# A change to a kernel

A Trainium2 kernel in raw Bass for eight cores. Each change is traced through the code before it is run; then its result is given, and at the end why.

## The inputs

From the reference program:

~~~python
kernel_name = 'mk_prb_d1_jaxref_4096_321ca8'
def setup_inputs(seed: int = 0):
    np.random.seed(seed)
    _w = jnp.asarray
    def _L0_attn_setup():
        import jax, jax.numpy as jnp
        import numpy as np
        H = 4096
        NH = 32
        QR = 1536
        KVR = 512
        RD = 64
        ND = 128
        VD = 128
        QK = RD + ND
        EPS = 1e-06
        THETA = 10000.0
        B, S = (2, 1024)
        def rmsnorm(x, w):
            norm = jnp.sqrt(jnp.sum(x * x, axis=-1, keepdims=True)) * x.shape[-1] ** (-0.5)
            return x / (norm + EPS) * w
        def rope_cos_sin(seq_len):
            inv_freq = 1.0 / THETA ** (jnp.arange(0, RD, 2, dtype=jnp.float32) / RD)
            t = jnp.arange(seq_len, dtype=jnp.float32)
            freqs = jnp.outer(t, inv_freq)
            emb = jnp.concatenate([freqs, freqs], -1)
            return (jnp.cos(emb), jnpp_cos_sin_dummy() if False else jnp.sin(emb))
        def rotate_half(x):
            x1, x2 = jnp.split(x, 2, axis=-1)
            return jnp.concatenate([-x2, x1], axis=-1)
        key = jax.random.key(seed)
        ks = jax.random.split(key, 8)
        sc = 0.02
        return {'hidden_states': jax.random.normal(ks[0], (B, S, H), jnp.float32), 'w_qa': jax.random.normal(ks[1], (H, QR), jnp.float32) * sc, 'g_qa': jnp.ones((QR,), jnp.float32), 'w_qb': jax.random.normal(ks[2], (QR, NH * QK), jnp.float32) * sc, 'w_kva': jax.random.normal(ks[3], (H, KVR + RD), jnp.float32) * sc, 'g_kva': jnp.ones((KVR,), jnp.float32), 'w_kvb': jax.random.normal(ks[4], (KVR, NH * (ND + VD)), jnp.float32) * sc, 'w_o': jax.random.normal(ks[5], (NH * VD, H), jnp.float32) * sc}
    _L0_attn_in = _L0_attn_setup()
    def _L0_ffn_setup():
        import jax, jax.numpy as jnp
        import numpy as np
        OUT, IN, RANK = (4096, 4096, 1024)
        B, T = (4, 4096)
        key = jax.random.key(seed)
        kx, ku, ks, kv = jax.random.split(key, 4)
        x = jax.random.normal(kx, (B, T, IN), dtype=jnp.float32)
        U = jax.random.normal(ku, (OUT, RANK), dtype=jnp.float32) / np.sqrt(OUT)
        S = jax.random.uniform(ks, (RANK,), dtype=jnp.float32, minval=0.1, maxval=10.0)
        S = jnp.sort(S)[::-1]
        V = jax.random.normal(kv, (IN, RANK), dtype=jnp.float32) / np.sqrt(IN)
        return {'x': x, 'U': U, 'S': S, 'V': V}
    _L0_ffn_in = _L0_ffn_setup()
    _d = {
        "L0_attn_hidden_states": _L0_attn_in["hidden_states"],
        "L0_attn_w_qa": _L0_attn_in["w_qa"],
        "L0_attn_g_qa": _L0_attn_in["g_qa"],
        "L0_attn_w_qb": _L0_attn_in["w_qb"],
        "L0_attn_w_kva": _L0_attn_in["w_kva"],
        "L0_attn_g_kva": _L0_attn_in["g_kva"],
        "L0_attn_w_kvb": _L0_attn_in["w_kvb"],
        "L0_attn_w_o": _L0_attn_in["w_o"],
        "L0_ffn_U": _L0_ffn_in["U"],
        "L0_ffn_S": _L0_ffn_in["S"],
        "L0_ffn_V": _L0_ffn_in["V"],
    }
    _x0 = _d["L0_attn_hidden_states"]
    _d["L0_attn_hidden_states"] = jax.random.normal(jax.random.fold_in(jax.random.key(seed), 1), (2, 4096, 4096), dtype=_x0.dtype)
    del _x0
    return _d
~~~

## The kernel

This version passes the check below. Parts that the changes do not touch are left out, as marked.

~~~python
import math
import numpy as np
from contextlib import ExitStack
import concourse.bass as bass
import concourse.mybir as mybir
from concourse.bass_utils import run_bass_kernel_spmd
F32 = mybir.dt.float32
BF16 = mybir.dt.bfloat16
AF = mybir.ActivationFunctionType
ALU = mybir.AluOpType
AX = mybir.AxisListType
D, QR, KVR, NH, RANK = 4096, 1536, 512, 32, 1024
TO, TB = 1024, 4096
RD, ND, VD = 64, 128, 128
DC, QRC, KVC, RC = D // 128, QR // 128, KVR // 128, RANK // 128
TSB, TSO, NQC, KS, NJ = TB // 128, TO // 128, TO // 512, TB // 128, D // 512
KVW, HW, KW = KVR + RD, ND + RD, ND + VD
EPS_LN, EPS_RMS = 1e-5, 1e-6
SCALE = (ND + RD) ** (-0.5)
NW = QRC + RC
NB, BT = TB // 256, 256
NSLOT = 5
KVH = 290
KVP = 2 * KVH
T0 = TSB - TSO
def build_program():
    nc = bass.Bass("TRN2", target_bir_lowering=False)
    def din(name, shape):
        return nc.dram_tensor(name, list(shape), F32, kind="ExternalInput").ap()
    xb = din("xb", (NB, 128, DC * BT))
    x = din("x", (TO, D))
    wcols = din("wcols", (NW, 128, DC * 128))
    g_qa = din("g_qa", (QR,))
    w_qb = din("w_qb", (QR, NH * HW))
    w_kva = din("w_kva", (128, DC * KVW))
    g_kva = din("g_kva", (KVR,))
    w_kvb = din("w_kvb", (KVR, NH * KW))
    w_o = din("w_o", (NJ, 128, NH * 512))
    uT_in = din("uT", (NJ, 128, RC * 512))
    Sv = din("Sv", (RANK,))
    tabs = din("tabs", (NB, 128, 256))
    ident = din("ident", (128, 128))
    perm2 = din("perm2", (128, 128))
# ... lines 44 to 46 left out
    out = nc.dram_tensor("out", [TO, D], F32, kind="ExternalOutput").ap()
    oT_st = nc.dram_tensor("oT_st", [NH, 128, TO], BF16, kind="Internal").ap()
    with ExitStack() as top:
        E = top.enter_context
        def sem(name):
            return E(nc.semaphore(name))
        def at(name, shape, dt, kb):
            return nc.alloc_sbuf_tensor_at(name, shape, dt, offset=16512 + int(kb * 1024))
# ... lines 55 to 67 left out
        NCONST = len(const_vals) + 6
        k_cnT = at("k_cnT", [128, KVC * TB], BF16, 2.53125)
# ... lines 70 to 87 left out
        X = at("X", [128, NSLOT * DC * BT], BF16, 90.53125)
        tab = at("tab", [128, NB * 256], BF16, 170.53125)
        wcol = [at(f"wcol{i}", [128, DC * 128], BF16, (178.53125, 186.53125, 154.53125, 162.53125)[i])
                for i in range(4)]
        mrB = at("mrB", [128, 2 * TO], F32, 194.53125)
        g_kvaB = at("g_kvaB", [128, KVR], F32, 202.53125)
        cwB = at("cwB", [128, KVP], F32, 204.53125)
        knopeT = [at("knopeT0", [128, TB], BF16, 154.53125), at("knopeT1", [128, TB], BF16, 90.53125)]
        V1h = [at("V1h0", [128, TB], BF16, 162.53125), at("V1h1", [128, TB], BF16, 98.53125)]
        PT = [at(f"PT{i}", [128, 1024], BF16, 106.53125 + 2 * i) for i in range(4)]
        qnopeT = [at(f"qnopeT{i}", [128, TO], BF16, 114.53125 + 2 * i) for i in range(2)]
        qropeM = [at(f"qropeM{i}", [65, TO], BF16, 118.53125 + 2 * i) for i in range(2)]
        qr = at("qr", [128, TO], BF16, 122.53125)
        qcos = at("qcos", [128, TO], BF16, 124.53125)
        qsin = at("qsin", [128, TO], BF16, 126.53125)
# ... lines 103 to 108 left out
        lnl = at("lnl", [128, 512], F32, 147.53125)
        rl = at("rl", [128, 512], F32, 149.53125)
        kdiag = at("kdiag", [128, 128], BF16, 151.53125)
        kmax = at("kmax", [128, 1], F32, 151.78125)
        wqn = [at(f"wqn{i}", [128, QRC * ND], BF16, 170.53125 + 8 * i) for i in range(2)]
        wqr = [at(f"wqr{i}", [128, QRC * 128], BF16, 173.53125 + 8 * i) for i in range(2)]
        wkvb = [at(f"wkvb{i}", [128, KVC * KW], BF16, 176.53125 + 8 * i) for i in range(2)]
        oTs = [at(f"oTs{i}", [128, TO], BF16, 194.53125 + 2 * i) for i in range(2)]
        oTq = at("oTq", [128, 12 * TO], BF16, 46.53125)
        oTk = at("oTk", [128, 16 * TO], BF16, 2.53125)
        oTc = at("oTc", [128, 2 * TO], BF16, 34.53125)
        wo_buf = [at("wo0", [128, NH * 512], BF16, 154.53125), at("wo1", [128, NH * 512], BF16, 90.53125)]
        uT = [at("uT0", [128, RC * 512], BF16, 186.53125), at("uT1", [128, RC * 512], BF16, 122.53125)]
        xres = [at(f"xres{i}", [128, 512], F32, 130.53125 + 2 * i) for i in range(2)]
        stage = [at(f"stage{i}", [128, 512], F32, 134.53125 + 2 * i) for i in range(2)]
        s_ps = [E(nc.psum_tensor(f"sps{i}", [128, 1024], F32)) for i in range(2)]
        av_ps = [E(nc.psum_tensor(f"avps{i}", [128, 512], F32)) for i in range(2)]
        f_ps = [E(nc.psum_tensor(f"fps{i}", [128, 512], F32)) for i in range(2)]
# ... lines 127 to 140 left out
        d_cq = sem("d_cq")
        t_q, s_sq, v_raw, t_ssq = sem("t_q"), sem("s_sq"), sem("v_raw"), sem("t_ssq")
        s_rt, v_ra, v_re, v_ri, v_rB = sem("s_rt"), sem("v_ra"), sem("v_re"), sem("v_ri"), sem("v_rB")
        t_h, v_h = sem("t_h"), sem("v_h")
        d_wqn = [sem(f"d_wqn{i}") for i in range(2)]
        d_wqr = [sem(f"d_wqr{i}") for i in range(2)]
        d_wkv = [sem(f"d_wkv{i}") for i in range(2)]
        t_k, s_k, s_ksq, t_ks = sem("t_k"), sem("s_k"), sem("s_ksq"), sem("t_ks")
        v_kx, v_kd, t_kb, v_kg = sem("v_kx"), sem("v_kd"), sem("t_kb"), sem("v_kg")
        t_qn, v_qn, s_qsn = sem("t_qn"), sem("v_qn"), sem("s_qsn")
        t_qr, v_qr, s_qsr, v_qc = sem("t_qr"), sem("v_qr"), sem("s_qsr"), sem("v_qc")
        t_pm, v_pm, v_rot = sem("t_pm"), sem("v_pm"), sem("v_rot")
        d_qra, d_qrb = sem("d_qra"), sem("d_qrb")
        t_qq, v_row = sem("t_qq"), sem("v_row")
        t_v, s_v = sem("t_v"), sem("s_v")
        t_s, s_exp, t_av, v_add = sem("t_s"), sem("s_exp"), sem("t_av"), sem("v_add")
# ... lines 157 to 160 left out
        d_wo0 = [sem(f"d_wo0_{i}") for i in range(4)]
        d_u = [sem(f"d_u{i}") for i in range(2)]
        d_xr = [sem(f"d_xr{i}") for i in range(2)]
        d_out = [sem(f"d_out{i}") for i in range(2)]
        t_out, v_out = sem("t_out"), sem("v_out")
        NST = 32
        def adds_done(g):
            return 15 * (g // 16) + max(g % 16, 1)
        def pairs(t):
            return t // 2 + 1
        QUNITS = [(0, 0), (1, 0), (2, 0), (0, 1), (1, 1), (2, 1)]
        QUNITS += [(c, hf) for c in range(3, QRC) for hf in range(NQC)]
        NQU = len(QUNITS)
        def chunk_done(e, i):
            if i < QRC:
                e.wait_ge(t_q, QUNITS.index((i, 1)) + 1)
            else:
                e.wait_ge(t_h, 2 * (i - QRC) + 2)
        def xslot(b):
            return (3 + b) % NSLOT
        def block_landed(e, b):
            e.wait_ge(d_x[xslot(b)], 32 * math.ceil(b / NSLOT))
        Xv = X[:].rearrange("p (s c n) -> p s c n", s=NSLOT, c=DC)
        def heads_stored(e, n):
            e.wait_ge(d_os[0], 16 * (n // 2))
            e.wait_ge(d_os[1], 16 * (n // 2))
        def store(e, n):
            j, tc, pb = n // TSO, n % TSO, n % 2
            e.wait_ge(v_out, n + 1)
            e.dma_start(out=out[tc * 128:(tc + 1) * 128, j * 512:(j + 1) * 512], in_=stage[pb][:]
                        ).then_inc(d_out[pb], 16)
        def sync_program(e):
            e.dma_start(out=ident_f32[:], in_=ident[:, :]).then_inc(d_c32, 16)
            e.dma_start(out=g_kvaB[:], in_=g_kva[None, :].broadcast_to((128, KVR))).then_inc(d_c32, 16)
            e.dma_start(out=g_qaT[:], in_=g_qa.rearrange("(c p) -> p c", p=128),
                        allow_slow_non_contiguous=True).then_inc(d_c32, 16)
            e.dma_start(out=SvT[:], in_=Sv.rearrange("(c p) -> p c", p=128),
                        allow_slow_non_contiguous=True).then_inc(d_c32, 16)
            for h in range(-1, NH):
                t = h + 1
                if h >= 1 and h % 2 == 0:
                    e.wait_ge(t_s, h * NST)
                    e.dma_start(out=qropeM[1][0:64, :], in_=qrot[64:128, :]).then_inc(d_qrb, 16)
                if h == 0:
# ... lines 205 to 208 left out
                if t < NH and t % 2 == 0:
                    e.wait_ge(v_rot, pairs(t))
                    if h >= 1:
                        e.wait_ge(t_s, h * NST)
                    e.dma_start(out=qropeM[0][0:64, :], in_=qrot[0:64, :]).then_inc(d_qra, 16)
                if h == NH - 2:
                    e.wait_ge(t_qn, NH * 2)
                    for k in range(3):
                        heads_stored(e, 4 * k + 4)
                        e.dma_start(out=oTq[:, 4 * k * TO:(4 * k + 4) * TO].rearrange("p (c n) -> p c n", c=4),
                                    in_=oT_st[4 * k:4 * k + 4, :, :].rearrange("c p n -> p c n")).then_inc(d_ot[k], 16)
            e.wait_ge(t_v, NH * 8)
            for k in range(3, 7):
                heads_stored(e, 4 * k + 4)
                e.dma_start(out=oTk[:, (4 * k - 12) * TO:(4 * k - 8) * TO].rearrange("p (c n) -> p c n", c=4),
                            in_=oT_st[4 * k:4 * k + 4, :, :].rearrange("c p n -> p c n")).then_inc(d_ot[k], 16)
            e.wait_ge(v_rot, NH // 2)
            heads_stored(e, 30)
# ... lines 227 to 242 left out
        def gpsimd_program(e):
# ... lines 244 to 260 left out
                    e.wait_ge(t_kv, 2 * (b - NSLOT) + 2)
                e.dma_start(out=Xv[:, s, :, :], in_=xb[b, :, :].rearrange("p (c n) -> p c n", c=DC)
                            ).then_inc(d_x[s], 16)
                e.dma_start(out=tab[:, b * 256:b * 256 + 256], in_=tabs[b, :, :]).then_inc(d_x[s], 16)
            def attention_weights(t):
                wb = t % 2
                e.dma_start(out=wkvb[wb][:].rearrange("p (c m) -> p c m", c=KVC),
                            in_=w_kvb[:, t * KW:(t + 1) * KW].rearrange("(c p) m -> p c m", p=128)
                            ).then_inc(d_wkv[wb], 16)
                e.dma_start(out=wqn[wb][:].rearrange("p (c m) -> p c m", c=QRC),
                            in_=w_qb[:, t * HW:t * HW + ND].rearrange("(c p) m -> p c m", p=128)
                            ).then_inc(d_wqn[wb], 16)
            def rotary_weights(k):
                for v in range(2):
                    e.dma_start(out=wqr[k % 2][:].rearrange("p (c m) -> p c m", c=QRC)[:, :, v * 64:v * 64 + 64],
                                in_=w_qb[:, (2 * k + v) * HW + ND:(2 * k + v) * HW + HW].rearrange("(c p) m -> p c m", p=128)
                                ).then_inc(d_wqr[k % 2], 16)
            for i in range(NW):
                if i == 2:
                    e.wait_ge(t_kv, 24)
                if i >= 4:
                    chunk_done(e, i - 4)
                e.dma_start(out=wcol[i % 4][:], in_=wcols[i, :, :]).then_inc(d_wcol[i % 4], 16)
                if i == 8:
                    e.wait_ge(v_kro, TSB)
                    attention_weights(0)
                    rotary_weights(0)
                if i == 18:
                    e.wait_ge(t_ssq, NQU)
                    e.dma_start(out=cosQ[:], in_=cosq[:, :]).then_inc(d_cq, 16)
                    e.dma_start(out=sinQ[:], in_=sinq[:, :]).then_inc(d_cq, 16)
            for t in range(1, NH):
                if t == 1:
                    chunk_done(e, 16)
                else:
                    e.wait_ge(t_v, (t - 1) * 8)
                attention_weights(t)
                if t % 2 == 0:
                    k = t // 2
                    if k >= 2:
                        e.wait_ge(t_qr, (k - 1) * 2)
                    rotary_weights(k)
            e.dma_start(out=uT[0][:], in_=uT_in[0, :, :]).then_inc(d_u[0], 16)
            e.wait_ge(t_v, NH * 8)
            e.wait_ge(t_av, (NH - 1) * NST)
            for k in range(4):
                c = slice(8 * k * 512, (8 * k + 8) * 512)
                e.dma_start(out=wo_buf[0][:, c], in_=w_o[0, :, c]).then_inc(d_wo0[k], 16)
            for j in range(1, NJ):
                wb = j % 2
                if j == 1:
                    e.wait_ge(t_av, NH * NST)
                    e.wait_ge(v_ls, 2 * NH)
                else:
                    e.wait_ge(t_out, (j - 1) * TSO)
                e.dma_start(out=wo_buf[wb][:], in_=w_o[j, :, :]).then_inc(d_wo[wb], 16)
                e.dma_start(out=uT[wb][:], in_=uT_in[j, :, :]).then_inc(d_u[wb], 16)
        def vector_program(e):
            e.memset(ropeP[64:65, :], 1.0).then_inc(v_const, 1)
# ... lines 320 to 327 left out
            def chain(it):
                S = 16 * (it % 2)
# ... lines 330 to 384 left out
            def centre(k, part):
                e.wait_ge(s_krp, T0 + 2 * k + 2)
                c = slice(part * DC // 2, (part + 1) * DC // 2)
                e.tensor_tensor(Xv[:, k, c, :], Xv[:, k, c, :],
                                mrB[:, k * BT:(k + 1) * BT][:, None, :].broadcast_to((128, DC // 2, BT)),
                                ALU.add).then_inc(v_cen, 1)
# ... lines 391 to 423 left out
            def rms(hf):
                c = slice(hf * 512, hf * 512 + 512)
                dev = mrB[:, TO + hf * 512:TO + hf * 512 + 512]
                e.wait_ge(s_rt, hf + 1)
                e.tensor_tensor(rstdB[:, c], rstdB[:, c], dev, ALU.mult).then_inc(v_ra, 1)
                e.wait_ge(v_ra, hf + 1)
                e.tensor_scalar(rstdB[:, c], rstdB[:, c], EPS_RMS, None, ALU.add).then_inc(v_re, 1)
                e.wait_ge(v_re, hf + 1)
                e.reciprocal(rstdB[:, c], rstdB[:, c]).then_inc(v_ri, 1)
                e.wait_ge(v_ri, hf + 1)
                e.tensor_tensor(rstdB[:, c], rstdB[:, c], dev, ALU.mult).then_inc(v_rB, 1)
# ... lines 435 to 459 left out
            def head_out(f):
                h, qc = f // 2, f % 2
                e.wait_ge(s_rl, f + 1)
                e.wait_ge(t_av, (f + 1) * 16)
                if qc == 0 and h >= 2:
                    e.wait_ge(d_os[h % 2], 16 * (h // 2))
                e.tensor_tensor(oTs[h % 2][:, qc * 512:qc * 512 + 512], av_ps[qc][:], rl[:], ALU.mult
                                ).then_inc(v_o, 1)
            for h in range(-1, NH):
                t = h + 1
                for i in range(NST):
# ... lines 471 to 474 left out
                    if t < NH:
# ... lines 476 to 502 left out
                        if t % 2 == 0:
# ... lines 504 to 508 left out
                            if i == 22 or i == 24:
                                n = (i - 22) // 2
                                c = slice(n * 512, n * 512 + 512)
                                e.wait_ge(t_pm, t + n + 1)
                                e.tensor_tensor(qsin[:, c], av_ps[0][:], sinQ[:, c], ALU.mult).then_inc(v_pm, 1)
                            if i == 25:
                                e.wait_ge(v_pm, t + 2)
# ... lines 516 to 520 left out
                        if i == 26 or i == 28:
# ... lines 522 to 524 left out
                            if n == 0 and h >= 1:
                                e.wait_ge(t_s, h * NST)
                            e.tensor_scalar(qropeM[t % 2][64:65, n * 512:n * 512 + 512], av_ps[0][64:65, :], -0.5,
                                            grow[64:65, 10:11], ALU.mult, ALU.add).then_inc(v_row, 1)
# ... lines 529 to 539 left out
        def scalar_program(e):
            e.wait_ge(v_const, NCONST)
            def keys_out(it):
                t = (it + 8) % TSB
                e.wait_ge(t_kcn, it + 1)
                e.activation(k_cnT[:].rearrange("p (c n) -> p c n", c=KVC)[:, :, t * 128:(t + 1) * 128],
                             kcn_ps[:].rearrange("p (c n) -> p c n", c=KVC), AF.Identity).then_inc(s_kct, 1)
                e.wait_ge(t_krp, it + 1)
                i = e.activation(ropeP[0:64, t * 128:(t + 1) * 128], krp_ps[0:64, 0:128], AF.Identity)
                if it >= T0:
                    i = e.activation(mrB[:].rearrange("p (b n) -> p b n", b=2)[:, :, t * 128:(t + 1) * 128],
                                     krp_ps[:, 128:384].rearrange("p (b n) -> p b n", b=2), AF.Identity)
                i.then_inc(s_krp, 1)
            for it in range(TSB):
                S = 16 * (it % 2)
# ... lines 555 to 573 left out
            def recip(f):
                e.wait_ge(t_l, f + 1)
                if f >= 1:
                    e.wait_ge(s_rl, f)
                e.activation(lnl[:], f_ps[f % 2 == 0][:], AF.Ln).then_inc(s_ln, 1)
                e.wait_ge(s_ln, f + 1)
                if f >= 1:
                    e.wait_ge(v_o, f)
                e.activation(rl[:], lnl[:], AF.Exp, scale=-1.0).then_inc(s_rl, 1)
            for h in range(-1, NH):
                t = h + 1
                for i in range(NST):
                    if i == 0 and 0 <= h:
                        e.wait_ge(t_v, h * 8 + 8)
                        e.activation(V1h[h % 2][:, 7 * 512:], f_ps[1][:], AF.Identity).then_inc(s_v, 1)
                    if i == 2 and h >= 1:
                        recip(2 * h - 1)
                    if i == 18 and h >= 0:
                        recip(2 * h)
                    if t < NH:
                        if 1 <= i <= 8:
                            n = i - 1
                            e.wait_ge(t_k, t * 8 + n + 1)
                            if n == 0 and h >= 1:
                                e.wait_ge(t_s, h * NST)
                            e.activation(knopeT[t % 2][:, n * 512:(n + 1) * 512], f_ps[n % 2][:], AF.Identity
                                         ).then_inc(s_k, 1)
# ... lines 601 to 607 left out
                        if i == 13:
                            e.wait_ge(v_qn, t * 2 + 2)
                            if t >= 1:
                                e.wait_ge(t_qq, t * 2)
                            e.activation(qsqn[:], qnopeT[t % 2][:], AF.Square).then_inc(s_qsn, 1)
                        if i == 17 and t % 2 == 0:
                            e.wait_ge(v_qr, t + 2)
                            if t >= 2:
                                e.wait_ge(t_qq, t * 2)
                            e.activation(qsqr[:], qr[:], AF.Square).then_inc(s_qsr, 1)
                        if i >= 18 and i % 2 == 0:
                            n = (i - 18) // 2
                            e.wait_ge(t_v, t * 8 + n + 1)
                            if n == 0 and h >= 1:
                                e.wait_ge(t_av, h * NST)
                            e.activation(V1h[t % 2][:, n * 512:(n + 1) * 512], f_ps[n % 2][:], AF.Identity
                                         ).then_inc(s_v, 1)
                    if h >= 0:
                        g = h * NST + i
                        e.wait_ge(t_s, g + 1)
                        if g >= 4:
                            e.wait_ge(t_av, g - 3)
                            e.wait_ge(v_add, adds_done(g - 4))
                        e.activation(PT[g % 4][:], s_ps[g % 2][:], AF.Exp, scale=SCALE).then_inc(s_exp, 1)
            recip(2 * NH - 1)
        def tensor_program(e):
            e.wait_ge(v_const, NCONST)
            def project(it, c):
                b, i2 = it // 2, it % 2
                xs = Xv[:, xslot(b), c, i2 * 128:i2 * 128 + 128]
                w = c * KVP
                first, last = c == 0, c == DC - 1
                e.matmul(kv_ps[i2][:, 0:KVH], xs, w_kva_bf[:, w:w + KVH], start=first, stop=last)
                e.matmul(kv_ps[i2][:, 512:512 + KVH], xs, w_kva_bf[:, w + KVH:w + KVP], start=first, stop=last)
                return e.matmul(gr_ps[i2][:, 0:128], xs, xs, start=first, stop=last)
# ... lines 643 to 687 left out
            def unit(n, w, hf):
                for c in range(DC):
                    if n == 0 and c == 8:
                        to_keys(TSB - 2)
                    i = e.matmul(qu_ps[n % 2][:], w[:, c * 128:(c + 1) * 128], Xv[:, 2 * hf:2 * hf + 2, c, :],
                                 start=(c == 0), stop=(c == DC - 1), skip_group_check=True)
                return i
            def squares(n):
                qrc, hf = QUNITS[n]
                e.wait_ge(s_sq, n + 1)
                e.matmul(ssq_ps[:, hf * 512:hf * 512 + 512], ones_bf[:], qsq[n % 2][:], start=(qrc == 0),
                         stop=(qrc == QRC - 1), skip_group_check=True).then_inc(t_ssq, 1)
            for n, (qrc, hf) in enumerate(QUNITS):
                e.wait_ge(d_wcol[qrc % 4], 16 * (qrc // 4 + 1))
# ... lines 702 to 715 left out
                if n == 6:
                    e.wait_ge(v_kda, 1)
                    e.wait_ge(s_krp, TSB)
                    e.matmul(krp_ps[:, 128:256], ones_bf[:], kd_a[:], start=True, stop=True,
                             skip_group_check=True).then_inc(t_kr2, 1)
            for n in range(RC * NQC):
                rc, hf = n // NQC, n % NQC
# ... lines 723 to 735 left out
            def scores(g):
                h, qc, p = g // NST, g // 16 % 2, g % 16
                q = slice(qc * 512, qc * 512 + 512)
                if g % NST == 0:
                    e.wait_ge(s_k, h * 8 + 8)
                    e.wait_ge(v_qn, h * 2 + 2)
                    e.wait_ge(v_row, h * 2 + 2)
                    if h % 2 == 0:
# ... lines 744 to 751 left out
                    e.matmul(o, knopeT[h % 2][:, k:k + 128], qnopeT[h % 2][:, q], start=True, stop=False)
                    i = e.matmul(o, ropeP[:, k:k + 128], qropeM[h % 2][:, q], start=False, stop=True)
                i.then_inc(t_s, 1)
            def av(g):
                h, qc, p = g // NST, g // 16 % 2, g % 16
                e.wait_ge(s_exp, g + 1)
                if qc == 0 and p % 2 == 0:
                    e.wait_ge(s_v, h * 8 + p // 2 + 1)
                if p == 0 and g >= NST:
                    e.wait_ge(v_o, g // 16 - 1)
                if p == 0 and qc == 0:
                    e.wait_ge(v_row, h * 2 + 2)
                if p == 0 and qc == 1 and h + 1 < NH:
                    e.wait_ge(v_kg, 2 * (h + 1) + 1)
                for u in range(2):
                    k = (2 * p + u) * 128
                    i = e.matmul(av_ps[qc][:], V1h[h % 2][:, k:k + 128], PT[g % 4][:, u * 512:u * 512 + 512],
                                 start=(p == 0 and u == 0), stop=(p == 15 and u == 1), skip_group_check=True)
                i.then_inc(t_av, 1)
            def sum_rows(f):
                e.wait_ge(v_ls, f + 1)
                e.matmul(f_ps[f % 2 == 0][:], ones_bf[:], lsum[:], start=True, stop=True).then_inc(t_l, 1)
            for h in range(-1, NH):
                t = h + 1
                w = t % 2
                for i in range(NST):
                    if h >= 0:
                        scores(h * NST + i)
                    if t < NH:
                        if i < 8:
                            if i == 0:
                                e.wait_ge(d_wkv[w], 16 * (t // 2 + 1))
                                if h >= 0:
                                    e.wait_ge(s_v, t * 8 - 1)
                                else:
                                    e.wait_ge(v_h, RC * NQC - 1)
                            elif i == 1:
                                if h >= 0:
                                    e.wait_ge(s_v, t * 8)
                                else:
                                    e.wait_ge(v_h, RC * NQC)
                            else:
                                e.wait_ge(s_k, t * 8 + i - 1)
                                if i == 2 and h >= 1:
                                    e.wait_ge(s_ln, 2 * h)
                            for c in range(KVC):
                                m = e.matmul(f_ps[i % 2][:], wkvb[w][:, c * KW:c * KW + ND],
                                             k_cnT[:, c * TB + i * 512:c * TB + i * 512 + 512],
                                             start=(c == 0), stop=(c == KVC - 1))
                            m.then_inc(t_k, 1)
                        elif i < 12:
                            n, half = (i - 8) // 2, i % 2
                            if i == 8:
# ... lines 805 to 811 left out
                            if half == 1:
                                m.then_inc(t_qn, 1)
                        elif i < 16:
                            n, half = (i - 12) // 2, i % 2
                            if t % 2 == 0:
                                if i == 12:
                                    e.wait_ge(d_wqr[t // 2 % 2], 32 * (t // 4 + 1))
                                if half == 0:
                                    e.wait_ge(v_qn, t * 2 + n + 1)
                                for c in range(6 * half, 6 * half + 6):
                                    m = e.matmul(f_ps[n][:], wqr[t // 2 % 2][:, c * 128:c * 128 + 128],
                                                 q_cnT[:, c * TO + n * 512:c * TO + n * 512 + 512],
                                                 start=(c == 0), stop=(c == QRC - 1))
                                if half == 1:
                                    m.then_inc(t_qr, 1)
                        else:
                            n, half = (i - 16) // 2, i % 2
                            if half == 0:
                                if n < 2:
                                    e.wait_ge(v_qn, t * 2 + n + 1)
                                    if t % 2 == 0:
                                        e.wait_ge(v_qr, t + n + 1)
                                    if n == 1 and h >= 0:
                                        e.wait_ge(s_ln, 2 * h + 1)
                                else:
                                    e.wait_ge(s_v, t * 8 + n - 1)
                            for slot in (2 * half, 2 * half + 1):
                                ts = n * 4 + slot
                                for c in range(KVC):
                                    m = e.matmul(f_ps[n % 2][:, slot * 128:(slot + 1) * 128],
                                                 k_cnT[:, c * TB + ts * 128:c * TB + ts * 128 + 128],
                                                 wkvb[w][:, c * KW + ND:c * KW + KW],
                                                 start=(slot == 0 and c == 0), stop=(slot == 3 and c == KVC - 1),
                                                 skip_group_check=True)
                            if half == 1:
                                m.then_inc(t_v, 1)
                        if 6 <= i <= 13:
                            n = i - 6
                            e.wait_ge(s_ksq, t * 4 + n // 2 + 1)
                            if n == 0 and h >= 1:
                                e.wait_ge(v_o, 2 * h)
                            for k in range(4):
# ... lines 854 to 858 left out
                        if i == 15:
                            e.wait_ge(v_kd, t + 1)
                            e.matmul(av_ps[1][:, 128:256], ones_bf[:], kdiag[:], start=True, stop=True,
                                     skip_group_check=True).then_inc(t_kb, 1)
                        if t % 2 == 0 and (i == 20 or i == 22):
                            n = (i - 20) // 2
                            e.wait_ge(v_qr, t + n + 1)
                            if n == 0 and h >= 0:
                                e.wait_ge(v_o, 2 * h + 1)
                            if n == 1:
                                e.wait_ge(v_pm, t + 1)
                            e.matmul(av_ps[0][:], perm2_bf[:], qr[:, n * 512:n * 512 + 512], start=True, stop=True,
                                     skip_group_check=True).then_inc(t_pm, 1)
                        if i == 25 or i == 27:
                            n = (i - 25) // 2
# ... lines 874 to 885 left out
                            e.matmul(av_ps[0][:], sel_bf[:, w * 128:w * 128 + 128], qsqr[:, c], start=False,
                                     stop=True, skip_group_check=True).then_inc(t_qq, 1)
                    if h >= 0:
                        if i == 1 and h >= 1:
                            e.wait_ge(s_k, min(t, NH - 1) * 8 + (1 if t < NH else 8))
                            sum_rows(2 * h - 1)
                        if i == 17:
                            if t < NH and t % 2 == 0:
                                e.wait_ge(v_qr, t + 2)
                            sum_rows(2 * h)
                        if h * NST + i >= 1:
                            av(h * NST + i - 1)
            def head_tokens(c, tc):
                src, k = (oTq, c) if c < 12 else (oTk, c - 12) if c < 28 else (oTc, c - 28) if c < 30 else (oTs[c - 30], 0)
                return src[:, k * TO + tc * 128:k * TO + tc * 128 + 128]
# ... lines 901 to 916 left out
            def ffn_part(n):
                j, tc = n // TSO, n % TSO
                if tc == 0:
                    e.wait_ge(d_u[j % 2], 16 * (j // 2 + 1))
                for rc in range(RC):
                    i = e.matmul(out_ps[n % 4], h1sT[:, rc * TO + tc * 128:rc * TO + tc * 128 + 128],
                                 uT[j % 2][:, rc * 512:(rc + 1) * 512], start=False, stop=(rc == RC - 1))
                return i
            e.wait_ge(s_exp, NH * NST - 1)
            heads_part(0, 0, 16)
            av(NH * NST - 1)
# ... lines 928 to 930 left out
            for n in range(1, NJ * TSO):
                j = n // TSO
                if n == 2:
                    e.wait_ge(s_exp, NH * NST)
                if n >= 4:
                    e.wait_ge(v_out, n - 3)
# ... lines 937 to 947 left out
def make_tables():
    t = np.arange(TB, dtype=np.float64)
    inv = 1.0 / (10000.0 ** (np.arange(0, RD, 2, dtype=np.float64) / RD))
    freqs = np.outer(t, inv)
    emb = np.concatenate([freqs, freqs], axis=-1)
    return np.cos(emb).astype(np.float32), np.sin(emb).astype(np.float32)
def make_consts():
    ident = np.eye(128, dtype=np.float32)
    perm2 = np.zeros((128, 128), dtype=np.float32)
    for o in (0, 64):
        for i in range(32):
            perm2[o + i + 32, o + i] = -1.0
            perm2[o + i, o + i + 32] = 1.0
    sel = np.zeros((128, 256), dtype=np.float32)
    sel[0:64, 0:128] = 1.0
    sel[64:128, 128:256] = 1.0
    return ident, perm2, sel
def make_in_map(weights, x_full, r):
# ... lines 966 to 973 left out
    m.update(xb=np.ascontiguousarray(xo).reshape(NB, 128, DC * BT),
             x=np.ascontiguousarray(x_full[own]),
             tabs=np.ascontiguousarray(tab.reshape(NB, 2, 128, 128).transpose(0, 2, 1, 3)).reshape(NB, 128, 256),
             cosq=np.tile(cos[own].T, (2, 1)), sinq=np.tile(sin[own].T, (2, 1)),
             ident=ident, perm2=perm2, sel=sel)
    return m
def by_partition(w):
    return np.ascontiguousarray(w.reshape(-1, 128, w.shape[1]).transpose(1, 0, 2)).reshape(128, -1)
def column_blocks(w):
    return np.stack([by_partition(w[:, j * 512:(j + 1) * 512]) for j in range(NJ)])
def kernel(L0_attn_hidden_states, L0_attn_w_qa, L0_attn_g_qa, L0_attn_w_qb,
           L0_attn_w_kva, L0_attn_g_kva, L0_attn_w_kvb, L0_attn_w_o,
           L0_ffn_U, L0_ffn_S, L0_ffn_V):
    nc = build_program()
    cols = np.concatenate([np.asarray(L0_attn_w_qa, dtype=np.float32),
                           np.asarray(L0_ffn_V, dtype=np.float32)], axis=1)
    weights = {
        "wcols": np.stack([by_partition(cols[:, i * 128:(i + 1) * 128]) for i in range(NW)]),
        "g_qa": np.ascontiguousarray(L0_attn_g_qa, dtype=np.float32),
        "w_qb": np.ascontiguousarray(L0_attn_w_qb, dtype=np.float32),
        "w_kva": by_partition(np.asarray(L0_attn_w_kva, dtype=np.float32)),
        "g_kva": np.ascontiguousarray(L0_attn_g_kva, dtype=np.float32),
        "w_kvb": np.ascontiguousarray(L0_attn_w_kvb, dtype=np.float32),
        "w_o": column_blocks(np.asarray(L0_attn_w_o, dtype=np.float32)),
        "uT": column_blocks(np.asarray(L0_ffn_U, dtype=np.float32).T),
        "Sv": np.ascontiguousarray(L0_ffn_S, dtype=np.float32),
    }
    x = np.asarray(L0_attn_hidden_states, dtype=np.float32)
    in_maps = []
    for core in range(8):
# ... lines 1004 to 1007 left out
    for core in range(8):
# ... lines 1009 to 1012 left out
~~~

## The check

Each version is built for the chip and then run in the instruction-level simulator with its race detector on. The run must end, and the outputs must be finite and agree with the reference within bounds. A version can fail by a data race, a semaphore race, a deadlock, NaN or inf, wrong values, a read of memory that it has not written, or a refusal by the build. The simulator fills memory that was never written with NaN and refuses most reads of bytes that still belong to an earlier tile. The race detector takes semaphore waits and drains, with what follows from them, as order. Queue order serves between TensorE's matmuls and transposes, except in the row-tile case below; on another engine it does not order a compute instruction's write after an earlier compute instruction's read, whatever the distance. It also counts as data races, when nothing orders them, two engines on one PSUM bank and 32-partition quadrant, reads included; two matmuls from different row tiles of one tiling mode into one bank and quadrant; and two Pool instructions in which different Q7 cores both read or both write the same 16 partitions, the cores being counted from each operand's start partition. A wait on an engine's compute instruction covers its earlier compute instructions. Most reads of SBUF or PSUM bytes last written under another tensor's name are refused, padding included.

## Change 1, to the kernel above

~~~diff
--- before.py
+++ after.py
@@ -34,7 +34,8 @@
     w_qb = din("w_qb", (QR, NH * HW))
     w_kva = din("w_kva", (128, DC * KVW))
     g_kva = din("g_kva", (KVR,))
-    w_kvb = din("w_kvb", (KVR, NH * KW))
+    wk_in = din("wk", (NH, 128, KVC * ND))
+    wv_in = din("wv", (NH // 2, 128, KVC * 2 * VD))
     w_o = din("w_o", (NJ, 128, NH * 512))
     uT_in = din("uT", (NJ, 128, RC * 512))
     Sv = din("Sv", (RANK,))
@@ -92,8 +93,8 @@
         mrB = at("mrB", [128, 2 * TO], F32, 194.53125)
         g_kvaB = at("g_kvaB", [128, KVR], F32, 202.53125)
         cwB = at("cwB", [128, KVP], F32, 204.53125)
-        knopeT = [at("knopeT0", [128, TB], BF16, 154.53125), at("knopeT1", [128, TB], BF16, 90.53125)]
-        V1h = [at("V1h0", [128, TB], BF16, 162.53125), at("V1h1", [128, TB], BF16, 98.53125)]
+        knopeT = [at("knopeT0", [128, TB], BF16, 186.53125), at("knopeT1", [128, TB], BF16, 198.53125)]
+        Vp = [at("Vp0", [128, 2 * TB], BF16, 154.53125), at("Vp1", [128, 2 * TB], BF16, 90.53125)]
         PT = [at(f"PT{i}", [128, 1024], BF16, 106.53125 + 2 * i) for i in range(4)]
         qnopeT = [at(f"qnopeT{i}", [128, TO], BF16, 114.53125 + 2 * i) for i in range(2)]
         qropeM = [at(f"qropeM{i}", [65, TO], BF16, 118.53125 + 2 * i) for i in range(2)]
@@ -112,7 +113,8 @@
         kmax = at("kmax", [128, 1], F32, 151.78125)
         wqn = [at(f"wqn{i}", [128, QRC * ND], BF16, 170.53125 + 8 * i) for i in range(2)]
         wqr = [at(f"wqr{i}", [128, QRC * 128], BF16, 173.53125 + 8 * i) for i in range(2)]
-        wkvb = [at(f"wkvb{i}", [128, KVC * KW], BF16, 176.53125 + 8 * i) for i in range(2)]
+        wv = [at(f"wv{i}", [128, KVC * 2 * VD], BF16, 176.53125 + 8 * i) for i in range(2)]
+        wk = [at("wk0", [128, KVC * ND], BF16, 206.53125), at("wk1", [128, KVC * ND], BF16, 152.53125)]
         oTs = [at(f"oTs{i}", [128, TO], BF16, 194.53125 + 2 * i) for i in range(2)]
         oTq = at("oTq", [128, 12 * TO], BF16, 46.53125)
         oTk = at("oTk", [128, 16 * TO], BF16, 2.53125)
@@ -144,7 +146,8 @@
         t_h, v_h = sem("t_h"), sem("v_h")
         d_wqn = [sem(f"d_wqn{i}") for i in range(2)]
         d_wqr = [sem(f"d_wqr{i}") for i in range(2)]
-        d_wkv = [sem(f"d_wkv{i}") for i in range(2)]
+        d_wk2 = [sem(f"d_wk2_{i}") for i in range(2)]
+        d_wv = [sem(f"d_wv{i}") for i in range(2)]
         t_k, s_k, s_ksq, t_ks = sem("t_k"), sem("s_k"), sem("s_ksq"), sem("t_ks")
         v_kx, v_kd, t_kb, v_kg = sem("v_kx"), sem("v_kd"), sem("t_kb"), sem("v_kg")
         t_qn, v_qn, s_qsn = sem("t_qn"), sem("v_qn"), sem("s_qsn")
@@ -164,6 +167,8 @@
         d_out = [sem(f"d_out{i}") for i in range(2)]
         t_out, v_out = sem("t_out"), sem("v_out")
         NST = 32
+        def values_before(h):
+            return min(16 + 8 * h, 16 * (NH // 2))
         def adds_done(g):
             return 15 * (g // 16) + max(g % 16, 1)
         def pairs(t):
@@ -217,6 +222,7 @@
                         heads_stored(e, 4 * k + 4)
                         e.dma_start(out=oTq[:, 4 * k * TO:(4 * k + 4) * TO].rearrange("p (c n) -> p c n", c=4),
                                     in_=oT_st[4 * k:4 * k + 4, :, :].rearrange("c p n -> p c n")).then_inc(d_ot[k], 16)
+            e.wait_ge(t_k, NH * 8)
             e.wait_ge(t_v, NH * 8)
             for k in range(3, 7):
                 heads_stored(e, 4 * k + 4)
@@ -264,9 +270,7 @@
                 e.dma_start(out=tab[:, b * 256:b * 256 + 256], in_=tabs[b, :, :]).then_inc(d_x[s], 16)
             def attention_weights(t):
                 wb = t % 2
-                e.dma_start(out=wkvb[wb][:].rearrange("p (c m) -> p c m", c=KVC),
-                            in_=w_kvb[:, t * KW:(t + 1) * KW].rearrange("(c p) m -> p c m", p=128)
-                            ).then_inc(d_wkv[wb], 16)
+                e.dma_start(out=wk[wb][:], in_=wk_in[t, :, :]).then_inc(d_wk2[wb], 16)
                 e.dma_start(out=wqn[wb][:].rearrange("p (c m) -> p c m", c=QRC),
                             in_=w_qb[:, t * HW:t * HW + ND].rearrange("(c p) m -> p c m", p=128)
                             ).then_inc(d_wqn[wb], 16)
@@ -275,6 +279,8 @@
                     e.dma_start(out=wqr[k % 2][:].rearrange("p (c m) -> p c m", c=QRC)[:, :, v * 64:v * 64 + 64],
                                 in_=w_qb[:, (2 * k + v) * HW + ND:(2 * k + v) * HW + HW].rearrange("(c p) m -> p c m", p=128)
                                 ).then_inc(d_wqr[k % 2], 16)
+            def value_weights(p):
+                e.dma_start(out=wv[p % 2][:], in_=wv_in[p, :, :]).then_inc(d_wv[p % 2], 16)
             for i in range(NW):
                 if i == 2:
                     e.wait_ge(t_kv, 24)
@@ -285,6 +291,7 @@
                     e.wait_ge(v_kro, TSB)
                     attention_weights(0)
                     rotary_weights(0)
+                    value_weights(0)
                 if i == 18:
                     e.wait_ge(t_ssq, NQU)
                     e.dma_start(out=cosQ[:], in_=cosq[:, :]).then_inc(d_cq, 16)
@@ -293,16 +300,21 @@
                 if t == 1:
                     chunk_done(e, 16)
                 else:
-                    e.wait_ge(t_v, (t - 1) * 8)
+                    e.wait_ge(t_qn, (t - 1) * 2)
                 attention_weights(t)
+                if t % 2 == 1 and t < NH - 1:
+                    p = (t + 1) // 2
+                    if p >= 2:
+                        e.wait_ge(t_v, 16 * (p - 1))
+                    value_weights(p)
                 if t % 2 == 0:
                     k = t // 2
                     if k >= 2:
                         e.wait_ge(t_qr, (k - 1) * 2)
                     rotary_weights(k)
+            e.wait_ge(t_qn, NH * 2)
+            e.wait_ge(t_av, (NH - 1) * NST)
             e.dma_start(out=uT[0][:], in_=uT_in[0, :, :]).then_inc(d_u[0], 16)
-            e.wait_ge(t_v, NH * 8)
-            e.wait_ge(t_av, (NH - 1) * NST)
             for k in range(4):
                 c = slice(8 * k * 512, (8 * k + 8) * 512)
                 e.dma_start(out=wo_buf[0][:, c], in_=w_o[0, :, c]).then_inc(d_wo0[k], 16)
@@ -580,12 +592,17 @@
                 if f >= 1:
                     e.wait_ge(v_o, f)
                 e.activation(rl[:], lnl[:], AF.Exp, scale=-1.0).then_inc(s_rl, 1)
+            def values_out(m):
+                p, n = m // 16, m % 16
+                e.wait_ge(t_v, m + 1)
+                e.activation(Vp[p % 2][:].rearrange("p (u k n) -> p k u n", u=2, k=KS)[:, 2 * n:2 * n + 2, :, :],
+                             f_ps[m % 2][:].rearrange("p (k u n) -> p k u n", k=2, u=2), AF.Identity
+                             ).then_inc(s_v, 1)
             for h in range(-1, NH):
                 t = h + 1
                 for i in range(NST):
-                    if i == 0 and 0 <= h:
-                        e.wait_ge(t_v, h * 8 + 8)
-                        e.activation(V1h[h % 2][:, 7 * 512:], f_ps[1][:], AF.Identity).then_inc(s_v, 1)
+                    if i == 0 and 0 <= h < NH - 1:
+                        values_out(values_before(h) - 1)
                     if i == 2 and h >= 1:
                         recip(2 * h - 1)
                     if i == 18 and h >= 0:
@@ -615,13 +632,12 @@
                             if t >= 2:
                                 e.wait_ge(t_qq, t * 2)
                             e.activation(qsqr[:], qr[:], AF.Square).then_inc(s_qsr, 1)
-                        if i >= 18 and i % 2 == 0:
-                            n = (i - 18) // 2
-                            e.wait_ge(t_v, t * 8 + n + 1)
-                            if n == 0 and h >= 1:
+                        if h < 0 and i >= 17:
+                            values_out(i - 17)
+                        if 0 <= h < NH - 2 and i >= 18 and i % 2 == 0:
+                            if i == 18 and h >= 2 and h % 2 == 0:
                                 e.wait_ge(t_av, h * NST)
-                            e.activation(V1h[t % 2][:, n * 512:(n + 1) * 512], f_ps[n % 2][:], AF.Identity
-                                         ).then_inc(s_v, 1)
+                            values_out(values_before(h) + (i - 18) // 2)
                     if h >= 0:
                         g = h * NST + i
                         e.wait_ge(t_s, g + 1)
@@ -755,8 +771,10 @@
             def av(g):
                 h, qc, p = g // NST, g // 16 % 2, g % 16
                 e.wait_ge(s_exp, g + 1)
-                if qc == 0 and p % 2 == 0:
-                    e.wait_ge(s_v, h * 8 + p // 2 + 1)
+                if qc == 0 and h % 2 == 0 and p == 0:
+                    e.wait_ge(s_v, h * 8 + 15)
+                if qc == 0 and h % 2 == 0 and p == 15:
+                    e.wait_ge(s_v, h * 8 + 16)
                 if p == 0 and g >= NST:
                     e.wait_ge(v_o, g // 16 - 1)
                 if p == 0 and qc == 0:
@@ -765,12 +783,21 @@
                     e.wait_ge(v_kg, 2 * (h + 1) + 1)
                 for u in range(2):
                     k = (2 * p + u) * 128
-                    i = e.matmul(av_ps[qc][:], V1h[h % 2][:, k:k + 128], PT[g % 4][:, u * 512:u * 512 + 512],
+                    i = e.matmul(av_ps[qc][:], Vp[h // 2 % 2][:, h % 2 * TB + k:h % 2 * TB + k + 128], PT[g % 4][:, u * 512:u * 512 + 512],
                                  start=(p == 0 and u == 0), stop=(p == 15 and u == 1), skip_group_check=True)
                 i.then_inc(t_av, 1)
             def sum_rows(f):
                 e.wait_ge(v_ls, f + 1)
                 e.matmul(f_ps[f % 2 == 0][:], ones_bf[:], lsum[:], start=True, stop=True).then_inc(t_l, 1)
+            def values(m, half):
+                ts = 2 * (m % 16) + half
+                for c in range(KVC):
+                    i = e.matmul(f_ps[m % 2][:, half * 256:half * 256 + 256],
+                                 k_cnT[:, c * TB + ts * 128:c * TB + ts * 128 + 128],
+                                 wv[m // 16 % 2][:, c * 2 * VD:(c + 1) * 2 * VD],
+                                 start=(half == 0 and c == 0), stop=(half == 1 and c == KVC - 1),
+                                 skip_group_check=True)
+                return i
             for h in range(-1, NH):
                 t = h + 1
                 w = t % 2
@@ -780,14 +807,14 @@
                     if t < NH:
                         if i < 8:
                             if i == 0:
-                                e.wait_ge(d_wkv[w], 16 * (t // 2 + 1))
+                                e.wait_ge(d_wk2[w], 16 * (t // 2 + 1))
                                 if h >= 0:
-                                    e.wait_ge(s_v, t * 8 - 1)
+                                    e.wait_ge(s_v, values_before(h) - 1)
                                 else:
                                     e.wait_ge(v_h, RC * NQC - 1)
                             elif i == 1:
                                 if h >= 0:
-                                    e.wait_ge(s_v, t * 8)
+                                    e.wait_ge(s_v, values_before(h))
                                 else:
                                     e.wait_ge(v_h, RC * NQC)
                             else:
@@ -795,7 +822,7 @@
                                 if i == 2 and h >= 1:
                                     e.wait_ge(s_ln, 2 * h)
                             for c in range(KVC):
-                                m = e.matmul(f_ps[i % 2][:], wkvb[w][:, c * KW:c * KW + ND],
+                                m = e.matmul(f_ps[i % 2][:], wk[w][:, c * ND:c * ND + ND],
                                              k_cnT[:, c * TB + i * 512:c * TB + i * 512 + 512],
                                              start=(c == 0), stop=(c == KVC - 1))
                             m.then_inc(t_k, 1)
@@ -824,27 +851,34 @@
                                                  start=(c == 0), stop=(c == QRC - 1))
                                 if half == 1:
                                     m.then_inc(t_qr, 1)
-                        else:
+                        elif h < 0:
+                            m = i - 16
+                            if m == 0:
+                                e.wait_ge(d_wv[0], 16)
+                            if m < 2:
+                                e.wait_ge(v_qn, m + 1)
+                                e.wait_ge(v_qr, m + 1)
+                            else:
+                                e.wait_ge(s_v, m - 1)
+                            values(m, 0)
+                            values(m, 1).then_inc(t_v, 1)
+                        elif h < NH - 2:
                             n, half = (i - 16) // 2, i % 2
+                            m = values_before(h) + n
                             if half == 0:
+                                if i == 16:
+                                    e.wait_ge(d_wv[m // 16 % 2], 16 * (m // 32 + 1))
                                 if n < 2:
                                     e.wait_ge(v_qn, t * 2 + n + 1)
                                     if t % 2 == 0:
                                         e.wait_ge(v_qr, t + n + 1)
-                                    if n == 1 and h >= 0:
+                                    if n == 1:
                                         e.wait_ge(s_ln, 2 * h + 1)
                                 else:
-                                    e.wait_ge(s_v, t * 8 + n - 1)
-                            for slot in (2 * half, 2 * half + 1):
-                                ts = n * 4 + slot
-                                for c in range(KVC):
-                                    m = e.matmul(f_ps[n % 2][:, slot * 128:(slot + 1) * 128],
-                                                 k_cnT[:, c * TB + ts * 128:c * TB + ts * 128 + 128],
-                                                 wkvb[w][:, c * KW + ND:c * KW + KW],
-                                                 start=(slot == 0 and c == 0), stop=(slot == 3 and c == KVC - 1),
-                                                 skip_group_check=True)
+                                    e.wait_ge(s_v, m - 1)
+                            v = values(m, half)
                             if half == 1:
-                                m.then_inc(t_v, 1)
+                                v.then_inc(t_v, 1)
                         if 6 <= i <= 13:
                             n = i - 6
                             e.wait_ge(s_ksq, t * 4 + n // 2 + 1)
@@ -987,13 +1021,15 @@
     nc = build_program()
     cols = np.concatenate([np.asarray(L0_attn_w_qa, dtype=np.float32),
                            np.asarray(L0_ffn_V, dtype=np.float32)], axis=1)
+    kvb = np.asarray(L0_attn_w_kvb, dtype=np.float32).reshape(KVR, NH, KW)
     weights = {
         "wcols": np.stack([by_partition(cols[:, i * 128:(i + 1) * 128]) for i in range(NW)]),
         "g_qa": np.ascontiguousarray(L0_attn_g_qa, dtype=np.float32),
         "w_qb": np.ascontiguousarray(L0_attn_w_qb, dtype=np.float32),
         "w_kva": by_partition(np.asarray(L0_attn_w_kva, dtype=np.float32)),
         "g_kva": np.ascontiguousarray(L0_attn_g_kva, dtype=np.float32),
-        "w_kvb": np.ascontiguousarray(L0_attn_w_kvb, dtype=np.float32),
+        "wk": np.stack([by_partition(kvb[:, t, 0:ND]) for t in range(NH)]),
+        "wv": np.stack([by_partition(kvb[:, 2 * p:2 * p + 2, ND:].reshape(KVR, 2 * VD)) for p in range(NH // 2)]),
         "w_o": column_blocks(np.asarray(L0_attn_w_o, dtype=np.float32)),
         "uT": column_blocks(np.asarray(L0_ffn_U, dtype=np.float32).T),
         "Sv": np.ascontiguousarray(L0_ffn_S, dtype=np.float32),
~~~

### Trace

1. Inventory of the diff.
 - Inputs: `w_kvb` is replaced by `wk` (NH,128,512) and `wv` (16,128,1024).
 - SBUF: `knopeT0/1` move to 186.53 and 198.53 KiB. `V1h` becomes `Vp0/1` of 16 KiB at 154.53 and 90.53.
 - SBUF: `wkvb` becomes `wv0/1` at 176.53 and 184.53, with `wk0` at 206.53 and `wk1` at 152.53.
 - Semaphores: `d_wkv` is split into `d_wk2` and `d_wv`. `values_before` is new.
 - Sync queue: `t_k` is waited on before `oTk`.
 - Pool queue: new loads, `t_qn` in place of `t_v` as a guard, and the `uT[0]` load moved behind waits.
 - Scalar: `values_out` replaces the V copies.
 - Tensor: `av` reads `Vp`, `values` computes two heads at once, and the waits are renumbered.
 - Host: `wk` and `wv` are packed.

2. Host shapes. `kvb` is (512, 32, 256). `by_partition` of (512, 128) gives (128, 512), and of (512, 256) gives (128, 1024). Column c*256+u*128+n of `wv` is chunk c, head u. These match `wk[w][:, c*ND:...]` and `wv[...][:, c*2*VD:...]`.

3. Is there room at the top? `wk0` is 4*128*2 = 1024 bytes. It ends at 16512 + 207.53125*1024 = 16512 + 212512 = 229024, below 224 KiB = 229376. It fits.

4. Value numbering. `values_before(-1)` is not used for the first pass. In h=-1, m = 0..15 at i = 16..31. For h=0, m = 16..23; for h=1, 24..31; for h=29, 248..255. The guard `h < NH - 2` stops at h=29, so all 256 are made once. Scalar copies m = 0..14 at i = 17..31 of h=-1, and m=15 at h=0, i=0. For h=0 it then copies 16..22, and `values_before(1)-1` = 23 follows at h=1, i=0. At h=30, i=0 it copies 255. The increments of `s_v` come in the order of m, so the counts agree.

5. Does `av` read V before it is copied? Head 0 waits `s_v >= 15` at p=0 and 16 at p=15. Pair p=14 reads key blocks 28 and 29, which m=14 wrote; p=15 reads 30 and 31, which m=15 wrote. Head 2 needs 31 and 32; head 30 needs 255 and 256. Odd heads follow the even head of their pair on the TensorE queue.

6. Is `Vp` overwritten early? Pair 2 (m=32 on) goes into `Vp0` at h=2, i=18, behind `t_av >= 64`, so heads 0 and 1 are done. Pair 3 goes into `Vp1` at h=4 behind 128. The h=3 copies continue pair 2 in the same buffer. That hazard is closed.

7. The `f_ps` banks. m%2 equals n%2, since every start is a multiple of 8. In h=-1, m=0 and 1 wait on `v_qn` and `v_qr`, and from m=2 `s_v >= m-1` covers value m-2. The next K matmuls wait `values_before(h)-1` and `values_before(h)`: 15 and 16 at h=0, then 23 and 24. Each bank is read out before it is rewritten.

8. `wv` loads. `wv1` takes pair 1 at t=1, with `d_wv[1] >= 16` for m = 16..31. `wv0` takes pair 2 at t=3 behind `t_v >= 16`, and m=32 waits 16*(32//32+1) = 32. The last pair, 15, is loaded at t=29. `wv1` at 184.53..186.53 lies in `wcol0` (178.53..186.53), whose last chunk is 16; `chunk_done(e, 16)` frees it.

9. `wk0` at 206.53..207.53 overlaps the tail of `cwB` (204.53 + 580*4 bytes = 206.80). Its load waits `v_kro >= TSB`. The readers of `cwB` are in lines left out, so nothing is concluded there.

10. What lies under `wk1`, 152.53..153.53? `X` starts at 90.53 and holds 5*32*256*2 = 81920 bytes, 80 KiB, so it ends at 170.53. Each slot is 16 KiB; slot 3 is 138.53..154.53. `wk1` starts 14 KiB into slot 3, at 512 bytes per chunk, so it covers c=28 and c=29 of slot 3.

11. Who still reads slot 3 when `wk1` is loaded? `unit` reads `Xv[:, 2 * hf:2 * hf + 2, c, :]` for all 32 chunks, so every unit with hf=1 reads slots 2 and 3. The loop `for n in range(RC * NQC)` has 16 units, n=0..15, with rc, hf = n//2, n%2. Its call lines are left out, but X is the only resident activation with D rows for the V chunks of `wcols`, and `chunk_done` counts two `t_h` per chunk.

12. When is `wk1` issued? The Pool queue leaves its `NW` loop after i=19, which waits for chunk 15, `t_h >= 8`. Then t=1 runs `chunk_done(e, 16)`: 2*(16-12)+2 = 10, so `t_h >= 10`, and `attention_weights(1)` at once starts `e.dma_start(out=wk[wb][:], in_=wk_in[t, :, :])` with wb=1. Units n = 10..15 are still ahead, and n = 11, 13 and 15 read slot 3 at c=28 and 29.

13. Does any line order them? Those units cannot be covered by `t_h >= 10`. On the other side, TensorE waits on `d_wk2[1]` only at h=0, i=0, far after the units; waiting for it in the units would have no reason in the printed code. So the write of `wk1` and three reads of X are unordered. The buffer that carried this load before sat at 184.53, in `wcol0`, where chunk 16 was the right guard; at 152.53 the guard has to be the last unit. The Trainium skill, on DMA engines, gives the completion semaphore as the author's ordering, and none joins these accesses.

14. The other new places under X: `Vp0` lies in slot 4 and wcol2/wcol3, and `Vp1` in slot 0. Both are written by ScalarE after matmuls that follow all units on TensorE; matmuls start and complete in program order there, as the skill's TensorE page states. `knopeT0` over `wcol1` and `knopeT1` over `mrB`, `g_kvaB` and `cwB` are likewise late writes behind `t_k`.

15. The tail. `uT[0]` over `knopeT0` waits `t_av >= 31*32`, so head 30, the last user of `knopeT0`, is done. `wo0` spans 154.53..186.53, over `Vp0`, whose last heads are 28 and 29; `t_qn >= 64` covers `wqn`. `oTk` over `k_cnT` now waits `t_k` as well as `t_v`.

16. Forecast. The one fault found is the `wk1` load into slot 3 of X while six units remain, and no schedule has an ordering for it. A race report is the likeliest first sign. If the DMA lands before unit 11, 13 or 15 reads c=28, the read could instead be refused as bytes written under another name, or give wrong `h1`. The overlap itself is a data race first of all.

Verdict before the run: it fails with a data race (chance of passing: 4 in 100).

### Result

The version failed with a data race.

~~~text
RaceCondition: Single-core race (core 0)
READ(X_74) without proper synchronization with prior op WRITE(wk1_117) that updates d_wk2_1 to 16, but this READ only waited on d_wk2_1 >= 0. The prior op is SDMA packets on SWDGE queue 0 (qPoolDynamic) engines 0,1,2,3,4,5,6,7,8,9,10,11,12,13,14,15 (#69 on engine 0).
Prior Instruction I-663 :  PL DMACopy out=[dt.bfloat16@wk1_117_set:[[512, 128], [1, 512]]] in=[dt.float32@wk_set+65536:[[512, 128], [1, 512]]] queue=qPoolDynamic mode=Copy oob_is_err=True cce_op=AluOpType.bypass single_packet=False ant_dge_precooked=False  update:S[d_wk2_1]+=16
Current Instruction I-17619 :  PE Matmult out=[dt.float32@fps1_set:[[512, 128], [1, 512]]] in=[dt.bfloat16@X_74_set+23552:[[40960, 128], [8192, 2], [1, 256]], dt.bfloat16@wcol1_77_set+3584:[[4096, 128], [1, 128]]] start_tensor_calc=False stop_tensor_calc=False tile_size=(128, 128) tile_position=(0, 0) 
~~~

## Trying a fix

Steps 10 to 13 found this: READ(X_74) at +23552 is slot 2, c=28, its pair row in slot 3 under wk1_117; with wcol1 and fps1 it is unit 11. `chunk_done(e, 16)` counts only ten units. The load must wait for all sixteen, `t_h >= 16`, before `attention_weights(1)`.

~~~diff
--- before.py
+++ after.py
@@ -299,5 +299,5 @@
             for t in range(1, NH):
                 if t == 1:
-                    chunk_done(e, 16)
+                    chunk_done(e, NW - 1)
                 else:
                     e.wait_ge(t_qn, (t - 1) * 2)
~~~

`chunk_done(e, 19)` waits `t_h >= 16`, the end of unit 15, so every read of slot 3 precedes the write of `wk1`. All `wcols` loads are issued before this wait, and TensorE needs `d_wk2[1]` only at h=0, so no deadlock is expected. Remaining risks are the readers of `cwB` under `wk0` and any left-out buffer near 152.53 KiB; both are likely harmless. Chance of passing: 84 in 100.

The patched version passed the check.

The run confirms that waiting for all sixteen units removes the race and that no deadlock follows; the patched version was not run on a chip. It cures the fault. It gives up the early start of `wqn1` and `wv1`, which lie in `wcol0` and needed only chunk 16; a narrower form would issue those two first and wait for the last unit only before `wk1`, since `wk1` is now the first load in `attention_weights` and a wait on the Pool queue also holds the loads behind it. "TensorE needs `d_wk2[1]` only at h=0" is false: it waits at i=0 of every even h. Naming unit 11 rested on left-out call lines.

## Why change 1 failed

The deciding rule, as the check states it, is that a DMA and an engine are ordered only by semaphore waits and drains, with what follows from them. Before the change this load went to `wkvb1` at 184.53, inside `wcol0`, whose last chunk is 16, so `chunk_done(e, 16)` was the right guard. A chip would be harmed too, since the DMA can replace X while the units read it.

The trace in hindsight. The forecast was right. Step 12 decided it, on the places found in step 10.

Step 13 has two slips. "TensorE waits on `d_wk2[1]` only at h=0, i=0" is false: the wait comes at i=0 of every even h, first at h=0. "three reads of X" is false: three units at c=28 and c=29 make six matmuls.

Step 11 rested on left-out call lines; the message bears out that a late hf=1 matmul reads slots 2 and 3 of X. Step 9 left the readers of `cwB` open; the patched version keeps that placement and passes in the simulator. The refusal or wrong `h1` of step 16 were not run. No second fault showed.

To carry over. When a weight buffer is moved to new bytes under an unchanged load, recompute which live tensor lies there and whether the guard counts that tensor's last reader, as here `chunk_done(e, 16)` freed `wcol0` but not slot 3 of X.
